# A change to a kernel

A Trainium2 kernel in raw Bass. Each change is traced through the code before it is run; then its result is given, and at the end why.

## The inputs

From the reference program:

~~~python
kernel_name = 'mk_xattn_ffn_d2_seqx_r8_52d185'
~~~

The reference program's inputs, by name, type and shape:

~~~text
x: float32 [4, 256, 256]
ctx_512: float32 [4, 256, 64]
mask_SxS2_bk1: bool [256, 256]
mask_BxS2_bf0: bool [4, 256]
L0_xattn_Wq: float32 [2048, 256]
L0_xattn_w_kc_q: float32 [16, 128, 192]
L0_xattn_w_kc_kv: float32 [16, 128, 64]
L0_xattn_W_qr: float32 [16, 192, 64]
L0_xattn_W_kr: float32 [16, 64, 64]
L0_xattn_Wo: float32 [256, 2048]
L0_ffn_w_fc: float32 [1024, 256]
L0_ffn_w_proj: float32 [256, 1024]
L1_xattn_Wq: float32 [64, 64]
L1_xattn_bq: float32 [64]
L1_xattn_Wk: float32 [64, 64]
L1_xattn_bk: float32 [64]
L1_ffn_w_router: float32 [256]
L1_ffn_b_router: float32 []
L1_ffn_norm1_w: float32 [256]
L1_ffn_wv: float32 [256, 256]
L1_ffn_bv: float32 [256]
L1_ffn_wo: float32 [256, 256]
L1_ffn_norm2_w: float32 [256]
L1_ffn_w_gate: float32 [256, 704]
L1_ffn_w_up: float32 [256, 704]
L1_ffn_w_down: float32 [704, 256]
~~~

## The kernel

This version passes the check below. Parts that the changes do not touch are left out, as marked.

~~~python
from contextlib import ExitStack
import concourse.bass as bass
from concourse import mybir
ALU = mybir.AluOpType
ACT = mybir.ActivationFunctionType
AX = mybir.AxisListType.X
F32 = mybir.dt.float32
F32R = mybir.dt.float32r
BF16 = mybir.dt.bfloat16
U16 = mybir.dt.uint16
U8 = mybir.dt.uint8
ABSMAX = bass.bass_isa.ReduceOp.absmax
P = 128
B, S, D = 4, 256, 256
TOK = B * S
NT = TOK // P
DK = D // P
H, K, DC, DCQ, R = 16, 128, 64, 192, 64
PAIRS = H // 2
RT = 2 * DCQ // P
CH = 512
FF0 = 4 * D
# ... lines 23 to 27 left out
MASKED = -1.5e38
NUNIT = 2 * B
SLOTS = 12
OUT_BANK = (0, 7, 2, 1, 3, 4, 5, 6)
EARLY = 3
PREPS = 4
PROBS = 3
QK_AFTER = (4, 6, 11, 13)
QSTEPS = 2 * RT
ALLQ = PAIRS * QSTEPS
GROUPS = 2 * PAIRS
HALF = DCQ // 2
Q_BANK = (0, 1, 3, 4, 5, 6)
PIECE = 512
W8_PIECES = 2 * DK * FF0 // PIECE
C_WQ = 0
C_KCQ = C_WQ + 2 * D
C_KCKV = C_KCQ + 2 * DCQ
C_WO = C_KCKV + 2 * DC
C_QR = C_WO + 2 * D
C_KR = C_QR + 2 * DCQ
BLOB = C_KR + P
NBLOB = 2
A_ID = 0
A_CT = A_ID + P
A_ST = A_CT + S
A_CN = A_ST + S
A_SN = A_CN + 2 * DC
CA = A_SN + 2 * DC
B_CQ = 0
B_SQ = B_CQ + RT * S
CB = B_SQ + RT * S
M_N1, M_N2, M_BV, M_BQ, M_BK, M_BR = 0, 2, 4, 6, 7, 8
CM = 9
def build(nc, x, ctx_t, ctx_n, blob, const_a, const_b, wq1_t, wk1_t, attn_mask, key_mask,
          w_fc_t, w_proj_t, small, w_router, wv_t, wo, w_gate, w_up, w_down, out):
    with ExitStack() as ctx:
        def sb(name, shape, dt=F32):
            return ctx.enter_context(nc.sbuf_tensor(name, shape, dt))
        def sem(name):
            return ctx.enter_context(nc.semaphore(name))
# ... lines 69 to 85 left out
        sm = sb("sm", [P, CM])
        wfc8 = sb("wfc8", [P, DK, FF0], BF16)
        wpr8 = sb("wpr8", [P, FT0, D], BF16)
        bf_m = sb("bf_m", [P, 2, TOK], BF16)
        ident16 = sb("ident16", [P, P], BF16)
# ... lines 91 to 117 left out
        with ExitStack() as loop_only:
            def part(name, shape, dt=F32R):
                return loop_only.enter_context(nc.sbuf_tensor(name, shape, dt))
# ... lines 121 to 130 left out
        wvs = sb("wvs", [P, DK, D])
        wos = sb("wos", [P, DK, D])
# ... lines 133 to 157 left out
        wvo = cb[:, 0:DK * D].rearrange("p (a b) -> p a b", a=DK)
        bvo = cb[:, DK * D:(DK + 1) * D]
        bvb = cb[:, (DK + 1) * D:(DK + 1) * D + DK * P].rearrange("p (a b) -> p a b", a=DK)
        bank = [ctx.enter_context(nc.psum_tensor(f"bank{i}", [P, 512], F32)) for i in range(8)]
        pq, pu, pT, pW = bank[0], bank[2], bank[4], bank[7]
        pS, pV = [bank[1], bank[3]], [bank[5], bank[6]]
        def fold_bank(f, i):
            return bank[i] if f == 0 and i < 3 else pW
        d_x, d_ca, d_cb, d_ctx, d_small, d_mask = (sem(n) for n in
                                                    ("d_x", "d_ca", "d_cb", "d_ctx", "d_small", "d_mask"))
        d_router, d_x2 = sem("d_router"), sem("d_x2")
        d_blob = [sem(f"d_blob{i}") for i in range(NBLOB)]
        d_wqk1, d_fc, d_pr, d_ffn1, d_wvo, d_out = (sem(n) for n in
                                                    ("d_wqk1", "d_fc", "d_pr", "d_ffn1", "d_wvo", "d_out"))
# ... lines 172 to 184 left out
        rot_ready, joined, rope_high = sem("rot_ready"), sem("joined"), sem("rope_high")
# ... lines 186 to 193 left out
        wmax_here, wscale_ready, wcast_ready, w8_ready = (sem(n) for n in
                                                         ("wmax_here", "wscale_ready", "wcast_ready", "w8_ready"))
# ... lines 196 to 207 left out
        vo_ready, vo_copied = sem("vo_ready"), sem("vo_copied")
        bvb_ready, wgu_ready = sem("bvb_ready"), sem("wgu_ready")
        res_ready, h_ready, ssq_ready = sem("res_ready"), sem("h_ready"), sem("ssq_ready")
        h2_ready = sem("h2_ready")
        gate_ready, silu_ready, act_ready = sem("gate_ready"), sem("silu_ready"), sem("act_ready")
        down_ready, y_ready, base_ready = sem("down_ready"), sem("y_ready"), sem("base_ready")
# ... lines 214 to 217 left out
        def w_view(f, start, n, parts=2):
            return wb[f % NBLOB][:, start:start + parts * n].rearrange("p (h n) -> p h n", h=parts)
        def w1_parts_of(w, i, folded):
            quarters = folded[:, 0:2 * DCQ].rearrange("p (u n) -> p u n", u=2)
            return ((w[:, i, 0:2 * P].rearrange("p (u n) -> p u n", u=2), quarters[:, :, 0:P]),
                    (w[:, i, 2 * P:3 * P].rearrange("p (u n) -> p u n", u=2), quarters[:, :, P:DCQ]))
        def w8_piece(j):
            half, lo = j // (W8_PIECES // 2), j % (W8_PIECES // 2) * PIECE
            dst = (wfc8, wpr8)[half][:].rearrange("p a b -> p (a b)")
            return half, (wst, wst2)[half][:, lo:lo + PIECE], dst[:, lo:lo + PIECE], \
                bf_m[:].rearrange("p a t -> p (a t)")[:, j % 4 * PIECE:(j % 4 + 1) * PIECE]
        def q_bank(m):
            return bank[Q_BANK[m]] if m < QSTEPS else pq
        def rots(n):
            if n == 1:
                return [cT[:, PAIRS - 3 + i, :].rearrange("p (a s) -> p a s", a=2) for i in range(3)]
            return [rot_low[:], rot_up[:], rot_z[:]]
        def hbuf(t):
            return big[:, 0:2, :].rearrange("p a (t d) -> p (a t) d", d=D)[:, t, :]
        def atbuf(t):
            return big[:, 2:4, :].rearrange("p a (t d) -> p (a t) d", d=D)[:, t, :]
        def res_bank(t):
            return bank[t]
        def silu(n):
            return tails[0][:, n % 2, 0, :]
        def gatedT(ft, lo, n):
            m = min(P, FF1 - ft * P)
            return [tails[0][:, 0, 1:3, :], tails[0][:, 1, 1:3, :], tails[1][:, 0, 0:2, :], tails[1][:, 1, 0:2, :],
                    big[:, 4:5, :].rearrange("p a (b s) -> p (a b) s", b=2),
                    big[:, 5:6, :].rearrange("p a (b s) -> p (a b) s", b=2)][ft][0:m, lo // CH, lo % CH:lo % CH + n]
        block = ctx.enter_context(nc.Block())
        @block.sync
        def _(sp):
            x_v = x.rearrange("(t p) d -> p t d", p=P)
            sp.dma_start(xs[:, 0:4, :], x_v[:, 0:4, :]).then_inc(d_x, 16)
            sp.dma_start(xs[:, 4:8, :], x_v[:, 4:8, :]).then_inc(d_x2, 16)
            sp.dma_start(ca[:], const_a).then_inc(d_ca, 16)
            sp.dma_start(wb[0], blob[0]).then_inc(d_blob[0], 16)
            sp.dma_start(cb[:], const_b).then_inc(d_cb, 16)
            sp.dma_start(wb[1], blob[1]).then_inc(d_blob[1], 16)
            sp.dma_start(ctxT[:], ctx_t.rearrange("p (a t) -> p a t", a=2)).then_inc(d_ctx, 16)
            sp.dma_start(ctxn, ctx_n.rearrange("(t p) d -> p t d", p=P)).then_inc(d_ctx, 16)
            sp.dma_start(sm[:], small).then_inc(d_small, 16)
            sp.wait_ge(turned, 4)
            sp.dma_start(wst.rearrange("p (k f) -> p k f", k=DK),
                         w_fc_t.rearrange("(k p) f -> p k f", p=P)).then_inc(d_fc, 16)
            sp.wait_ge(kv_ready, 1)
            sp.dma_start(wst2.rearrange("p (k f) -> p k f", k=FT0),
                         w_proj_t.rearrange("(k p) f -> p k f", p=P)).then_inc(d_pr, 16)
            for f in range(NBLOB, PAIRS):
                sp.wait_ge(prep_ready, PREPS * (f - NBLOB + 1))
                sp.dma_start(wb[f % NBLOB], blob[f]).then_inc(d_blob[f % NBLOB], 16)
            sp.wait_ge(prep_ready, PREPS * PAIRS)
            sp.dma_start(wg, w_gate.rearrange("(k p) f -> p k f", p=P)).then_inc(d_ffn1, 16)
            sp.dma_start(wu, w_up.rearrange("(k p) f -> p k f", p=P)).then_inc(d_ffn1, 16)
            sp.wait_ge(scores_ready, NUNIT * PAIRS)
            sp.dma_start(ctx1[:], ctx_t[0:HK1, 0:TOK]).then_inc(ctx1_here, 16)
            sp.dma_start(wqk1[:, 0, :], wq1_t).then_inc(d_wqk1, 16)
            sp.dma_start(wqk1[:, 1, :], wk1_t).then_inc(d_wqk1, 16)
            sp.dma_start(mA[:], attn_mask.rearrange("(a p) s -> p a s", p=P)).then_inc(d_mask, 16)
            sp.dma_start(mK[:].rearrange("p b s -> p (b s)"),
                         key_mask.rearrange("(o b) s -> o (b s)", o=1).to_broadcast([P, TOK])).then_inc(d_mask, 16)
            sp.dma_start(wvs[:], wv_t.rearrange("(k p) f -> p k f", p=P)).then_inc(d_wvo, 16)
            sp.dma_start(wos[:], wo.rearrange("(k p) f -> p k f", p=P)).then_inc(d_wvo, 16)
            sp.dma_start(wr[:], w_router.rearrange("(o d) -> o d", o=1).to_broadcast([P, D])).then_inc(d_router, 16)
            full = FF1 // P
            sp.dma_start(wd[:, 0:full, :],
                         w_down[0:full * P, :].rearrange("(k p) f -> p k f", p=P)).then_inc(d_ffn1, 16)
            sp.dma_start(wd[0:FF1 - full * P, full, :], w_down[full * P:FF1, :]).then_inc(d_ffn1, 16)
            out_v = out.rearrange("(t p) d -> p t d", p=P)
            for t in range(NT):
                sp.wait_ge(y_ready, t + 1)
                sp.dma_start(out_v[:, t, :], qk1[:, t, :]).then_inc(d_out, 16)
            sp.wait_ge(d_out, 16 * NT)
        @block.gpsimd
        def _(pool):
            steps = [0]
            def in_order(ins):
                steps[0] += 1
                ins.then_inc(pool_step, 1)
                pool.wait_ge(pool_step, steps[0])
            def power(n, a, b, o):
                pool.wait_ge(variance_ready, n)
                pool.tensor_tensor(o, a, b, ALU.pow).then_inc(power_ready, 1)
# ... lines 302 to 307 left out
            def turn_keys(i, tab):
                t = ca[:, tab:tab + S].unsqueeze(1).to_broadcast([P, B, S])
                cv = ctxT[:, i, :].rearrange("p (b s) -> p b s", b=B)
                pool.tensor_tensor(cv, cv, t, ALU.mult).then_inc(kv_turned, 1)
            def join(n, z):
                pool.wait_ge(rot_ready, RT * n + 2 + z)
                low, up, rz = rots(n)
                if z:
                    pool.tensor_tensor(rz[:, 0, :], rz[:, 0, :], rz[:, 1, :], ALU.add).then_inc(joined, 1)
                else:
                    pool.tensor_tensor(low, low, up, ALU.add).then_inc(joined, 1)
            def norm_probs(n):
                pool.wait_ge(sum_turned, n + 1)
                p = prob[n % PROBS]
                pool.tensor_tensor(p[:], p[:], rinv[:, n % PROBS, :].unsqueeze(2).to_broadcast([P, 2, S]),
                                   ALU.mult).then_inc(normed, 1)
# ... lines 324 to 341 left out
            in_order(ins)
            in_order(pool.tensor_tensor(kv_rows, kv_rows, kt.rearrange("p b a d -> p (b a) d"), ALU.add))
            pool.memset(ones, 1.0)
            pool.memset(pad, 0.0).then_inc(kva_ready, 1)
            join(1, 1)
            for it in range(1, PAIRS + 1):
                for slot in range(SLOTS):
                    m = QSTEPS * it + slot // 2
                    if 2 <= slot <= NUNIT + 1:
                        norm_probs(NUNIT * (it - 1) + slot - 2)
                    if slot % 2 == 1 and m < ALLQ and m % RT:
                        join(m // RT, m % RT - 1)
            pool.wait_ge(d_mask, 32)
            in_order(pool.tensor_scalar(ktmp[:].rearrange("p (b s) -> p b s", b=B), mK[:], MASKED, None,
                                        ALU.mult))
            for b in range(B):
                mb = mbias[:, 2 * b:2 * b + 2, :]
                kb = ktmp[:, b * S:(b + 1) * S].unsqueeze(1).to_broadcast([P, 2, S])
                in_order(pool.tensor_scalar(mb, mA[:], MASKED, None, ALU.mult))
                ins = pool.tensor_tensor(mb, mb, kb, ALU.add)
            ins.then_inc(mbias_ready, 1)
            pool.wait_ge(d_small, 16)
            pool.wait_ge(rot_ready, ALLQ)
            for k in range(DK):
                in_order(pool.memset(bvb[:, k, :], 1.0))
                ins = pool.tensor_scalar(bvb[:, k, :], bvb[:, k, :], sm[:, M_BV + k:M_BV + k + 1], None, ALU.mult)
            ins.then_inc(bvb_ready, 1)
            def scale_rows(w):
                for k in range(DK):
                    ins = pool.tensor_scalar(w[:, k, :], w[:, k, :], sm[:, M_N2 + k:M_N2 + k + 1], None, ALU.mult)
                ins.then_inc(wgu_ready, 1)
            pool.wait_ge(d_ffn1, 64)
            scale_rows(wg)
            power(2, c_ve[:], minus_half[:], c_y[:])
            pool.wait_ge(inv_ready, 1)
            for t in range(NT):
                pool.tensor_scalar(xn[:, t, :], xs[:, t, :], negmean[:, t:t + 1], xscale[:, t:t + 1],
                                   ALU.add, ALU.mult).then_inc(v_ready, 1)
            scale_rows(wu)
            def powers(n, gr):
                lo, hi = gr * NT // 2, (gr + 1) * NT // 2
                power(n, c_ve[:, lo:hi], minus_half[:, lo:hi], c_y[:, lo:hi])
            for n, gr in ((3, 0), (4, 1), (5, 0), (6, 0), (7, 0), (8, 1), (9, 1), (10, 1)):
                powers(n, gr)
            pool.wait_ge(norm_ready, 3 * NT)
            pool.tensor_tensor(qk1[:], xs[:], xn[:], ALU.add).then_inc(base_ready, 1)
        @block.scalar
        def _(act):
            def turned_copy(first, dst, done, parts):
                for n, i in enumerate(parts):
                    act.wait_ge(turned, first + n + 1)
                    act.copy(dst[:, i % 2, (i // 2) * CH:(i // 2 + 1) * CH], bank[4 + i][:]).then_inc(done, 1)
            def fold_copy(f, i):
                pW = fold_bank(f, i)
                act.wait_ge(prep_ready, PREPS * f + i + 1)
                if i < 2:
                    for to, src in w1_parts_of(w1[f % 2][0], i, pW):
                        ins = act.copy(to, src)
                    ins.then_inc(w1_high, 1)
                elif i == 2:
                    act.copy(wqk[f % 2][0][:], pW[:, 0:RT * P]).then_inc(wqk_high, 1)
                else:
                    act.copy(wkvo[:, f, :], pW[:, 0:D]).then_inc(wkvo_ready, 1)
            fold_copy(0, 0)
            fold_copy(0, 1)
# ... lines 407 to 409 left out
            def rope_high_xy(n):
                act.wait_ge(joined, 2 * n + 1)
                if n >= 2:
                    act.wait_ge(u_ready, RT * (n - 2) + 2)
                act.copy(qr[n % 2][0][:, 0:2, :], rots(n)[0]).then_inc(rope_high, 1)
            def rope_high_z(n):
                act.wait_ge(joined, 2 * n + 2)
                if n >= 2:
                    act.wait_ge(u_ready, RT * (n - 2) + 3)
                act.copy(qr[n % 2][0][:, 2, :], rots(n)[2][:, 0, :]).then_inc(rope_high, 1)
            def u_copy(n):
                act.wait_ge(u_ready, RT * (n + 1))
                if n >= 2:
                    act.wait_ge(scores_ready, NUNIT // 2 * (n - 1))
                for h in range(2):
                    lo, hi = h * DC, (h + 1) * DC
                    ins = act.copy(uT[n % 2][lo:hi, h, :], pu[lo:hi, :])
                ins.then_inc(u_high, 1)
# ... lines 428 to 432 left out
            act.wait_ge(kv_ready, 1)
            act.copy(kvT[0][:], ktmp[:]).then_inc(kv_high, 1)
            rope_high_xy(1)
            u_copy(0)
            fold_copy(1, 2)
            fold_copy(1, 3)
            for it in range(1, PAIRS + 1):
                f, g = it, it - 1
                for slot in range(SLOTS):
                    m = QSTEPS * it + slot // 2
                    if 4 <= slot <= NUNIT + 3:
                        n = NUNIT * g + slot - 4
                        act.wait_ge(probsT_ready, n + 1)
                        if n >= 2:
                            act.wait_ge(pv_ready, n - 1)
                        act.copy(probT[n % 2][:].rearrange("p a s -> p (a s)"), pT[:]).then_inc(probsT_copied, 1)
                    if 1 <= slot <= NUNIT:
                        n = NUNIT * g + slot - 1
# ... lines 451 to 466 left out
                    if f + 1 < PAIRS and slot in (2, 4, 6, 8):
                        fold_copy(f + 1, slot // 2 - 1)
                    if 3 <= it < 3 + W8_PIECES // 2 and slot in (0, 11):
                        j = 2 * (it - 3) + slot // 11
                        half, src, _, step = w8_piece(j)
                        act.wait_ge(wscale_ready, 1)
                        if j >= 4:
                            act.wait_ge(w8_ready, j - 3)
                        act.activation(step, src, ACT.Abs, scale=wsi20[:, half:half + 1])
                        act.activation(src, src, ACT.Copy, scale=wsi[:, half:half + 1]).then_inc(wcast_ready, 1)
            def step_sizes(c):
                for t in range(4 * c, 4 * c + 4):
                    act.wait_ge(v_ready, t + 1)
                    act.activation(steps_x[:, t, :], xn[:, t, :], ACT.Abs, scale=2.0 ** 20).then_inc(m_ready, 1)
            def x8T_copies(c):
                act.wait_ge(x8T_ready, c + 1)
                for k in range(DK):
                    act.copy(x8T[:, k, c * CH:(c + 1) * CH],
                             bank[4 + 2 * c + k][:].bitcast(BF16)[:, 0:CH]).then_inc(x8T_copied, 1)
            def z_square(n):
                c, ft = n // FT0, n % FT0
                act.wait_ge(z_copied, n + 1)
                r = relu[:, ft, c * CH:(c + 1) * CH]
                act.activation(r, r, ACT.Square).then_inc(z2_ready, 1)
            act.wait_ge(d_small, 16)
            for i in range(2):
                for c in range(2):
                    n = 2 * i + c
                    act.wait_ge(qk_ready, n + 1)
                    act.activation(proj1[:, i, c * CH:(c + 1) * CH], bank[4 + n][0:HK1, :], ACT.Identity,
                                   bias=sm[0:HK1, M_BQ + i:M_BQ + i + 1]).then_inc(qk_copied, 1)
            step_sizes(0)
            step_sizes(1)
            x8T_copies(0)
            x8T_copies(1)
            for n in range(2 * FT0):
                z_square(n)
                if n in QK_AFTER:
                    b = QK_AFTER.index(n)
                    act.wait_ge(qk_ready, 4 + b + 1)
                    act.activation(qk1[:, 2 * b:2 * b + 2, :].rearrange("p a s -> p (a s)"), bank[4 + b][:], ACT.Copy,
                                   scale=float(HK1) ** -0.5).then_inc(qk_copied, 1)
            act.wait_ge(hscale_ready, 1)
            act.wait_ge(w8_ready, W8_PIECES)
            act.wait_ge(mbias_ready, 1)
            act.wait_ge(z2_ready, 2 * FT0)
            for t in range(NT):
                r = relu[:, :, t * P:(t + 1) * P]
                if t >= 3:
                    act.wait_ge(h8_ready, t - 2)
                m = hm[t % 3].rearrange("p (f s) -> p f s", f=FT0)
                act.activation(m, r, ACT.Copy, scale=sc[:, 1:2])
                v = hv[t % 3].rearrange("p (f s) -> p f s", f=FT0)
                act.activation(v, r, ACT.Copy, scale=sc[:, 0:1]).then_inc(square_ready, 1)
            for k in range(DK):
                act.wait_ge(vo_ready, k + 1)
                act.activation(wvo[:, k, :], bank[k][:, 0:D], ACT.Copy,
                               scale=sm[:, M_N1 + k:M_N1 + k + 1]).then_inc(vo_copied, 1)
            act.wait_ge(vo_ready, 3)
            act.copy(bvo, bank[2][:, 0:D]).then_inc(vo_copied, 1)
            def softmax(c):
                act.wait_ge(gated_ready, c + 1)
                for t in range(4 * c, 4 * c + 4):
                    act.activation(xn[:, t, :], xn[:, t, :], ACT.Exp, bias=c_m[:, t:t + 1],
                                   accum_out=ssq[:, t:t + 1]).then_inc(soft_ready, 1)
            softmax(0)
            turned_copy(4, tailT, turned_copied, (0, 1))
            def h_squares(c):
                for t in range(4 * c, 4 * c + 4):
                    act.wait_ge(h_ready, t + 1)
                    act.activation(mbias[:, t, :], hbuf(t), ACT.Square, accum_out=ssq[:, t:t + 1]).then_inc(ssq_ready, 1)
            h_squares(0)
# ... lines 539 to 553 left out
        def _(dve):
            steps = [0]
            def in_order(ins):
                steps[0] += 1
                ins.then_inc(dve_step, 1)
                dve.wait_ge(dve_step, steps[0])
            def newton(n, o, lo=0, hi=NT):
                y, w, ve = c_y[:, lo:hi], c_t[:, lo:hi], c_ve[:, lo:hi]
                dve.wait_ge(power_ready, n)
                in_order(dve.tensor_tensor(w, y, y, ALU.mult))
                in_order(dve.tensor_tensor(w, w, ve, ALU.mult))
                in_order(dve.tensor_scalar(w, w, -0.5, 1.5, ALU.mult, ALU.add))
                in_order(dve.tensor_tensor(o[:, lo:hi], y, w, ALU.mult))
            def aggregate(n, lo=0, hi=NT):
                for t in range(lo, hi):
                    ins = dve.bn_aggr(mv[:, t, :], stats[:, t, :])
                in_order(ins)
                dve.tensor_scalar(c_ve[:, lo:hi], mv[:, lo:hi, 1], 1e-5, None, ALU.add).then_inc(variance_ready, 1)
                dve.wait_ge(variance_ready, n)
            def statistics(n):
                aggregate(n)
                newton(n, rstd)
            def normalise(t):
                return dve.tensor_scalar(xn[:, t, :], xs[:, t, :], mv[:, t, 0:1], rstd[:, t:t + 1],
                                         ALU.subtract, ALU.mult)
            def w1_low(f, i):
                dve.wait_ge(w1_high, 2 * f + i + 1)
                for (to, src), (high, _) in zip(w1_parts_of(w1[f % 2][1], i, fold_bank(f, i)),
                                                w1_parts_of(w1[f % 2][0], i, fold_bank(f, i))):
                    ins = dve.tensor_tensor(to, src, high.bitcast(F32), ALU.subtract)
                ins.then_inc(w1_parts, 1)
            def wqk_low(f):
                dve.wait_ge(wqk_high, f + 1)
                dve.tensor_tensor(wqk[f % 2][1][:], fold_bank(f, 2)[:, 0:RT * P], wqk[f % 2][0][:].bitcast(F32),
                                  ALU.subtract).then_inc(wqk_parts, 1)
            def turned_low(i):
                dst = (i % 2, slice((i // 2) * CH, (i // 2 + 1) * CH))
                dve.wait_ge(turned_high, i + 1)
                dve.tensor_tensor(xnT[1][:, dst[0], dst[1]], bank[4 + i][:], xnT[0][:, dst[0], dst[1]].bitcast(F32),
                                  ALU.subtract).then_inc(turned_copied, 1)
            def tokens(ap):
                return ap.rearrange("p (b s) -> p b s", b=2)
            def angles(tab, r, lo=0, hi=P):
                return tab[lo:hi, r, :].unsqueeze(1).to_broadcast([hi - lo, 2, S])
            def rope(m):
# ... lines 599 to 610 left out
                else:
# ... lines 612 to 614 left out
                    for lo, to in ((0, DC), (DC, 0)):
                        ins = dve.tensor_tensor(tokens(rz[to:to + DC, 1, :]), tokens(src[lo:lo + DC, :]),
                                                angles(sinq, 2, lo, lo + DC), ALU.mult)
                ins.then_inc(rot_ready, 1)
            def rope_lows(n, half):
                dve.wait_ge(rope_high, 2 * n + half + 1)
                r = slice(0, 2) if half == 0 else slice(2, 3)
                src = rots(n)[0] if half == 0 else rots(n)[2][:, 0:1, :]
                dve.tensor_tensor(qr[n % 2][1][:, r, :], src, qr[n % 2][0][:, r, :].bitcast(F32),
                                  ALU.subtract).then_inc(rope_low, 1)
# ... lines 625 to 632 left out
            dve.wait_ge(d_ca, 16)
            dve.tensor_copy(ident16[:], ident).then_inc(ident16_ready, 1)
            for i in range(2):
                w1_low(0, i)
# ... lines 637 to 642 left out
            def u_low(n):
                dve.wait_ge(u_high, n + 1)
                for h in range(2):
                    lo, hi, other = h * DC, (h + 1) * DC, (1 - h) * DC
                    ins = dve.tensor_tensor(uT[n % 2][other:other + DC, h, :], pu[lo:hi, :],
                                            uT[n % 2][lo:hi, h, :].bitcast(F32), ALU.subtract)
                ins.then_inc(u_copied, 1)
# ... lines 650 to 666 left out
            for it in range(1, PAIRS + 1):
                f, g = it, it - 1
                for slot in range(SLOTS):
                    m = QSTEPS * it + slot // 2
                    if 1 <= slot <= NUNIT:
# ... lines 672 to 675 left out
                        dve.tensor_reduce(negmax[:, n % 2, :], pS[n % 2][:].rearrange("p (a s) -> p a s", a=2), AX, ALU.max,
                                          negate=True).then_inc(max_ready, 1)
                    if 2 <= slot <= NUNIT + 1:
                        n = NUNIT * g + slot - 2
# ... lines 680 to 706 left out
                    if it == 2 and slot == 10:
                        dve.wait_ge(wmax_turned, 1)
                        in_order(dve.tensor_reduce(wcol[:], pW[:, 0:P], AX, ALU.max))
                        dve.tensor_scalar(wdiag[:], ident[:, 0:2], wcol[:], None, ALU.mult).then_inc(wdiag_ready, 1)
                    if it == 3 and slot == 0:
                        dve.wait_ge(wmax_here, 1)
                        in_order(dve.tensor_scalar(ws[:], pW[:, P:P + 2], 1.0 / FP8_MAX, 1e-6, ALU.mult, ALU.max))
                        in_order(dve.reciprocal(wsi[:], ws[:]))
                        dve.tensor_scalar(wsi20[:], wsi[:], 2.0 ** 20, None, ALU.mult).then_inc(wscale_ready, 1)
                    if 3 <= it < 4 + W8_PIECES // 2 and slot in (1, 3):
                        j = 2 * (it - 3) - (slot == 1)
                        if 0 <= j < W8_PIECES:
# ... lines 719 to 722 left out
                            dve.scalar_tensor_tensor(out=dst, in0=step, scalar=1.5 * 2.0 ** 14, in1=src,
                                                     op0=ALU.max, op1=ALU.subtract).then_inc(w8_ready, 1)
            for t in range(NT):
                dve.wait_ge(attn_ready, t + 1)
# ... lines 727 to 747 left out
            in_order(dve.reciprocal(sc[:, 3:4], sc[:, 2:3]))
            dve.wait_ge(w8_ready, W8_PIECES)
            dve.tensor_scalar(xscale[:], rstd[:], sc[:, 3:4], None, ALU.mult).then_inc(inv_ready, 1)
            for t in range(NT):
                dve.wait_ge(m_ready, t + 1)
# ... lines 753 to 779 left out
            def x2_tile(t):
                dve.wait_ge(mlp_ready, t + 1)
                dve.scalar_tensor_tensor(out=xs[:, t, :], in0=bank[4 + t % 4][:, 0:D], scalar=sc[:, 2:3],
                                         in1=xs[:, t, :], op0=ALU.mult, op1=ALU.add).then_inc(x2_ready, 1)
                dve.wait_ge(x2_ready, t + 1)
                return dve.bn_stats(stats[:, t, :], xs[:, t, :])
            half = NT // 2
            groups = ((0, half), (half, NT))
            def gate_scores(gr):
                for t in range(*groups[gr]):
                    dve.scalar_tensor_tensor(out=xn[:, t, :], in0=xs[:, t, :], scalar=mv[:, t, 0:1], in1=qk1[:, t, :],
                                             op0=ALU.subtract, op1=ALU.mult).then_inc(norm_ready, 1)
            def mask_scores(gr):
                lo, hi = groups[gr]
                newton(3 + gr, rstd, lo, hi)
                dve.wait_ge(norm_ready, NT + hi)
                for t in range(lo, hi):
                    ins = dve.scalar_tensor_tensor(out=xn[:, t, :], in0=xn[:, t, :], scalar=rstd[:, t:t + 1],
                                                   in1=mbias[:, t, :], op0=ALU.mult, op1=ALU.add)
                in_order(ins)
            def largest(gr):
                lo, hi = groups[gr]
                dve.tensor_reduce(c_m[:, lo:hi], xn[:, lo:hi, :], AX, ALU.max, negate=True).then_inc(gated_ready, 1)
            def x3_tiles(gr):
                lo, hi = groups[gr]
                dve.wait_ge(soft_ready, hi)
                in_order(dve.reciprocal(c_r[:, lo:hi], ssq[:, lo:hi]))
                for t in range(lo, hi):
                    dve.scalar_tensor_tensor(out=xs[:, t, :], in0=xn[:, t, :], scalar=c_r[:, t:t + 1],
                                             in1=xs[:, t, :], op0=ALU.mult, op1=ALU.add).then_inc(x3_ready, 1)
                for t in range(lo, hi):
                    dve.wait_ge(x3_ready, t + 1)
                    ins = dve.bn_stats(stats[:, t, :], xs[:, t, :])
                in_order(ins)
                aggregate(5 + 3 * gr, lo, hi)
            def norm_tiles(gr):
                lo, hi = groups[gr]
                newton(5 + 3 * gr, rstd, lo, hi)
                for t in range(lo, hi):
                    normalise(t).then_inc(norm_ready, 1)
                in_order(dve.tensor_tensor(c_ve[:, lo:hi], rstd[:, lo:hi], rstd[:, lo:hi], ALU.mult))
                in_order(dve.tensor_tensor(c_ve[:, lo:hi], c_ve[:, lo:hi], mv[:, lo:hi, 1], ALU.mult))
                dve.tensor_scalar(c_ve[:, lo:hi], c_ve[:, lo:hi], 1e-6, None, ALU.add).then_inc(variance_ready, 1)
            def h_tiles(gr):
                newton(6 + 3 * gr, r1, *groups[gr])
                dve.wait_ge(vo_copied, 3)
                dve.wait_ge(norm_ready, 2 * NT + groups[gr][1])
                for t in range(*groups[gr]):
                    dve.wait_ge(res_ready, t + 1)
                    in_order(dve.scalar_tensor_tensor(out=atbuf(t), in0=res_bank(t)[:, 0:D], scalar=r1[:, t:t + 1],
                                                      in1=bvo, op0=ALU.mult, op1=ALU.add))
                    dve.tensor_tensor(hbuf(t), atbuf(t), xn[:, t, :], ALU.add).then_inc(h_ready, 1)
            def h_square(gr):
                lo, hi = groups[gr]
                dve.wait_ge(ssq_ready, hi)
                dve.tensor_scalar(c_ve[:, lo:hi], ssq[:, lo:hi], 1.0 / D, 1e-6, ALU.mult,
                                  ALU.add).then_inc(variance_ready, 1)
            def h2_tiles(gr):
                lo, hi = groups[gr]
                dve.wait_ge(variance_ready, 7 + 3 * gr)
                newton(7 + 3 * gr, r2, lo, hi)
                for t in range(lo, hi):
                    dve.tensor_scalar(hbuf(t), hbuf(t), r2[:, t:t + 1], None, ALU.mult).then_inc(h2_ready, 1)
            for t in range(NT + 2):
                if t < NT:
# ... lines 845 to 905 left out
        def _(pe):
            def turn(n, src, ready, per, parts):
                for i in parts:
                    c, k = i // 2, i % 2
                    for t in range(4):
                        if k == 0:
                            pe.wait_ge(ready, per + 4 * c + t + 1)
                        ins = pe.transpose(bank[4 + i][:, t * P:(t + 1) * P], src(4 * c + t)[:, k * P:(k + 1) * P], ident)
                    ins.then_inc(turned, 1)
            def product(o, a, b, start, stop):
                pe.matmul(o, a[0], b[0], start=start, stop=False)
                pe.matmul(o, a[0], b[1], start=False, stop=False)
                return pe.matmul(o, a[1], b[0], start=False, stop=stop)
# ... lines 919 to 948 left out
            def latent_q(m):
# ... lines 950 to 954 left out
                if m > QSTEPS:
                    pe.wait_ge(rot_ready, m)
                elif m == QSTEPS:
                    pe.wait_ge(rot_ready, 1)
                for k in range(DK):
                    ins = product(q_bank(m)[:], [w[:, k, r * P:(r + 1) * P] for w in w1[f % 2]],
                                  [w[:, k, c * CH:(c + 1) * CH] for w in xnT], k == 0, k == DK - 1)
                ins.then_inc(q_ready, 1)
            def latent_u(n, r):
                f = n // 2
                pe.wait_ge(rope_low, 2 * n + r // 2 + 1)
                if r == 0:
                    pe.wait_ge(wqk_parts, f + 1)
                    if n:
                        pe.wait_ge(u_copied, n)
                product(pu[:], [w[:, r * P:(r + 1) * P] for w in wqk[f % 2]],
                        [w[:, r, :] for w in qr[n % 2]], r == 0, r == RT - 1).then_inc(u_ready, 1)
            def scores(g, k):
# ... lines 973 to 977 left out
                else:
                    pe.wait_ge(rot_ready, 2 + n)
                for st in range(2):
                    at = (b % 2) * S + st * P
# ... lines 982 to 985 left out
            def turn_probs(g, k):
                n = NUNIT * g + k
                pe.wait_ge(normed, n + 1)
                if n:
                    pe.wait_ge(probsT_copied, n)
                else:
                    pe.wait_ge(rot_ready, QSTEPS)
                for lt in range(2):
                    for st in range(2):
                        ins = pe.transpose(pT[:, lt * S + st * P:lt * S + (st + 1) * P],
                                           prob[n % PROBS][:, st, lt * P:(lt + 1) * P], ident)
                ins.then_inc(probsT_ready, 1)
            def context(g, k):
                b, h = k // 2, k % 2
                n = NUNIT * g + k
                pe.wait_ge(probsT_copied, n + 1)
                if h == 0 and B * g + b >= 2:
                    pe.wait_ge(cT_copied, B * g + b - 1)
                for lt in range(2):
                    ins = pe.matmul(pV[b % 2][:, 0:S], kva[:, (2 * (2 * b + lt) + 1 - h) * DC:(2 * (2 * b + lt) + 1 - h) * DC + P],
                                    probT[n % 2][:, lt, :], start=(h == 0 and lt == 0), stop=(h == 1 and lt == 1))
                ins.then_inc(pv_ready, 1)
            def project(t, f):
                return pe.matmul(bank[OUT_BANK[t]][:, 0:D], cT[:, f, t * P:(t + 1) * P], wkvo[:, f, :],
                                 start=(f == 0), stop=(f == PAIRS - 1))
# ... lines 1011 to 1027 left out
            for it in range(1, PAIRS + 1):
                f, g = it, it - 1
                for slot in range(SLOTS):
# ... lines 1031 to 1044 left out
                    if it == PAIRS and 1 <= slot:
                        for n in range(2 * slot - 2, min(2 * slot, EARLY * (PAIRS - 1))):
                            t, pair = n // (PAIRS - 1), n % (PAIRS - 1)
                            if n == 0:
                                pe.wait_ge(cT_copied, B * (PAIRS - 1))
                                pe.wait_ge(rot_ready, ALLQ)
                                pe.wait_ge(wkvo_ready, PAIRS)
                            if t == 2:
# ... lines 1053 to 1064 left out
                    if it == 2 and slot == 11:
                        pe.wait_ge(wdiag_ready, 1)
                        pe.matmul(pW[:, P:P + 2], ones, wdiag[:], start=True, stop=True).then_inc(wmax_here, 1)
                    if 3 <= slot <= NUNIT + 2:
                        turn_probs(g, slot - 3)
            pe.wait_ge(wkvo_ready, PAIRS)
            for t in range(NT):
                pe.wait_ge(cT_copied, B * (PAIRS - 1) + t // 2 + 1)
                if t == EARLY:
                    pe.wait_ge(probs_ready, NUNIT * PAIRS)
                    pe.wait_ge(probsT_copied, NUNIT * PAIRS)
                for f in range(PAIRS):
                    if t >= EARLY or f == PAIRS - 1:
                        ins = project(t, f)
                ins.then_inc(attn_ready, 1)
            pe.wait_ge(x1_ready, NT)
            def largest_everywhere(n, w):
                pe.wait_ge(pad_ready, n)
                pe.transpose(bank[n - 1][:, 0:P], pad, ident).then_inc(turned_max, 1)
                pe.wait_ge(cast_ready, n)
                pe.matmul(bank[n + 1][:, 0:w], ones, cast[:, 0:w], start=True, stop=True).then_inc(everywhere, 1)
            def turn_x8(c):
                for t in range(4 * c, 4 * c + 4):
                    pe.wait_ge(x8_ready, t + 1)
                    for k in range(DK):
                        ins = pe.transpose(bank[4 + 2 * c + k][:].bitcast(BF16)[:, t % 4 * P:(t % 4 + 1) * P],
                                           x8[:, t, k * P:(k + 1) * P], ident16[:])
                ins.then_inc(x8T_ready, 1)
            def expand(n):
                c, ft = n // FT0, n % FT0
                if ft == 0:
                    pe.wait_ge(x8T_copied, 2 * c + 2)
                if n >= 4:
                    pe.wait_ge(z_copied, n - 3)
                for k in range(DK):
                    ins = pe.matmul(bank[n % 4][:], wfc8[:, k, ft * P:(ft + 1) * P],
                                    x8T[:, k, c * CH:(c + 1) * CH], start=(k == 0), stop=(k == DK - 1))
                ins.then_inc(z_ready, 1)
            pe.wait_ge(d_wqk1, 32)
            pe.wait_ge(ctx1_here, 16)
            for i in range(2):
                for c in range(2):
                    pe.matmul(bank[4 + 2 * i + c][0:HK1, :], wqk1[:, i, :], ctx1[:, c * CH:(c + 1) * CH],
                              start=True, stop=True).then_inc(qk_ready, 1)
            largest_everywhere(1, 2)
            pe.wait_ge(qk_copied, 4)
            pe.wait_ge(ident16_ready, 1)
            turn_x8(0)
            turn_x8(1)
            pe.wait_ge(w8_ready, W8_PIECES)
            pe.wait_ge(inv_ready, 1)
            for n in range(2 * FT0):
                expand(n)
                if n + 2 in QK_AFTER:
                    b = QK_AFTER.index(n + 2)
                    if b == 2:
                        pe.wait_ge(x8T_copied, 4)
                    for a in range(2):
                        t = 2 * b + a
                        ins = pe.matmul(bank[4 + b][:, a * S:(a + 1) * S], proj1[:, 0, t * P:(t + 1) * P],
                                        proj1[:, 1, b * S:(b + 1) * S], start=True, stop=True)
                    ins.then_inc(qk_ready, 1)
            largest_everywhere(2, 4)
            pe.wait_ge(qk_copied, 8)
            pe.wait_ge(d_wvo, 32)
            pe.wait_ge(hscale_ready, 1)
            for m in range(DK):
                for k in range(DK):
                    ins = pe.matmul(bank[m][:, 0:D], wvs[:, k, m * P:(m + 1) * P], wos[:, k, :],
                                    start=(k == 0), stop=(k == DK - 1))
                ins.then_inc(vo_ready, 1)
            pe.wait_ge(bvb_ready, 1)
            for k in range(DK):
                ins = pe.matmul(bank[2][:, 0:D], bvb[:, k, :], wos[:, k, :], start=(k == 0), stop=(k == DK - 1))
            ins.then_inc(vo_ready, 1)
            for t in range(NT):
                pe.wait_ge(h8_ready, t + 1)
                if t >= 4:
                    pe.wait_ge(x2_ready, t - 3)
                for ft in range(FT0):
                    ins = pe.matmul(bank[4 + t % 4][:, 0:D], h8[:, ft, t * P:(t + 1) * P], wpr8[:, ft, :],
                                    start=(ft == 0), stop=(ft == FT0 - 1))
                ins.then_inc(mlp_ready, 1)
            def turn_norm(c):
                turn(1, lambda t: xn[:, t, :], norm_ready, 2 * NT, (2 * c, 2 * c + 1))
            def attend(c):
                pe.wait_ge(turned_copied, 6 + 4 * c)
                for t in range(4 * c, 4 * c + 4):
                    for k in range(DK):
                        ins = pe.matmul(res_bank(t)[:, 0:D], tailT[:, k, t * P:(t + 1) * P], wvo[:, k, :],
                                        start=(k == 0), stop=(k == DK - 1))
                    ins.then_inc(res_ready, 1)
            pe.wait_ge(x2_ready, NT)
            pe.wait_ge(vo_copied, 3)
            turn_norm(0)
            attend(0)
            pe.wait_ge(wgu_ready, 2)
            turn(2, hbuf, h2_ready, 0, (0, 1))
            pe.wait_ge(h_ready, 4)
            for n in range(2 * FT1):
                c, ft = n // FT1, n % FT1
                if ft == 0:
                    pe.wait_ge(turned_copied, 8 + 4 * c)
                m = min(P, FF1 - ft * P)
                if n >= 2:
                    pe.wait_ge(act_ready, n - 1)
                for w, bk in ((wg, bank[2 * (n % 2)]), (wu, bank[2 * (n % 2) + 1])):
                    for k in range(DK):
                        ins = pe.matmul(bk[0:m, :], w[:, k, ft * P:ft * P + m], tailT[:, k, c * CH:(c + 1) * CH],
                                        start=(k == 0), stop=(k == DK - 1))
                ins.then_inc(gate_ready, 1)
# ... lines 1176 to 1179 left out
                if n == 4:
                    turn(2, hbuf, h2_ready, 0, (2, 3))
            for t in range(NT):
                pe.wait_ge(act_ready, FT1 * (t // 4 + 1))
# ... lines 1184 to 1194 left out
    def sincos(dim):
        expo = np.arange(0, dim, 2, dtype=np.float32) / np.float32(dim)
        inv = (1 / (10000.0 ** expo.astype(np.float64)).astype(np.float32)).astype(np.float32)
        f = np.repeat(np.arange(S, dtype=np.float32)[:, None] * inv[None, :], 2, axis=1).astype(np.float64)
        return np.sin(f).astype(np.float32), np.cos(f).astype(np.float32)
# ... lines 1200 to 1213 left out
def kernel(x, ctx_512, mask_SxS2_bk1, mask_BxS2_bf0, L0_xattn_Wq, L0_xattn_w_kc_q, L0_xattn_w_kc_kv,
# ... lines 1215 to 1224 left out
    def paired(w):
        return w.reshape(PAIRS, 2, w.shape[1], w.shape[2]).transpose(0, 2, 1, 3).reshape(PAIRS, w.shape[1], -1)
    wq = paired(a(L0_xattn_Wq).reshape(H, K, D))
    wo_t = paired(a(L0_xattn_Wo).T.reshape(H, K, D))
    def diagonal(w):
        heads = w.reshape(PAIRS, 2, w.shape[1], w.shape[2])
        o = np.zeros((PAIRS, 2, w.shape[1], 2, w.shape[2]), np.float32)
        for h in range(2):
            o[:, h, :, h, :] = heads[:, h]
        return o.reshape(PAIRS, 2 * w.shape[1], 2 * w.shape[2])
# ... lines 1235 to 1258 left out
    args = {name: nc.dram_tensor(f"in_{name}", v.shape, mybir.dt.from_np(v.dtype), kind="ExternalInput").ap()
            for name, v in arrays.items()}
    out = nc.dram_tensor("out", (TOK, D), F32, kind="ExternalOutput").ap()
# ... lines 1262 to 1265 left out
~~~

## The check

Each version is built for the chip and then run in the instruction-level simulator with its race detector on. The run must end, and the outputs must be finite and agree with the reference within bounds. A version can fail by a data race, a semaphore race, a deadlock, NaN or inf, wrong values, a read of memory that it has not written, or a refusal by the build. The simulator fills memory that was never written with NaN and refuses most reads of bytes that still belong to an earlier tile. The race detector takes semaphore waits and drains, with what follows from them, as order. Queue order serves between TensorE's matmuls and transposes, except in the row-tile case below; on another engine it does not order a compute instruction's write after an earlier compute instruction's read, whatever the distance. It also counts as data races, when nothing orders them, two engines on one PSUM bank and 32-partition quadrant, reads included; two matmuls from different row tiles of one tiling mode into one bank and quadrant; and two Pool instructions in which different Q7 cores both read or both write the same 16 partitions, the cores being counted from each operand's start partition. A wait on an engine's compute instruction covers its earlier compute instructions. Most reads of SBUF or PSUM bytes last written under another tensor's name are refused, padding included.

## Change 1, to the kernel above

~~~diff
--- before.py
+++ after.py
@@ -238,6 +238,8 @@
             return big[:, 2:4, :].rearrange("p a (t d) -> p (a t) d", d=D)[:, t, :]
         def res_bank(t):
             return bank[t]
+        def vo_bank(i):
+            return (bank[1][:, 0:D], bank[3][:, 0:D], bank[1][:, D:2 * D])[i]
         def silu(n):
             return tails[0][:, n % 2, 0, :]
         def gatedT(ft, lo, n):
@@ -351,6 +353,12 @@
                         norm_probs(NUNIT * (it - 1) + slot - 2)
                     if slot % 2 == 1 and m < ALLQ and m % RT:
                         join(m // RT, m % RT - 1)
+            pool.wait_ge(d_small, 16)
+            pool.wait_ge(rot_ready, ALLQ)
+            for k in range(DK):
+                in_order(pool.memset(bvb[:, k, :], 1.0))
+                ins = pool.tensor_scalar(bvb[:, k, :], bvb[:, k, :], sm[:, M_BV + k:M_BV + k + 1], None, ALU.mult)
+            ins.then_inc(bvb_ready, 1)
             pool.wait_ge(d_mask, 32)
             in_order(pool.tensor_scalar(ktmp[:].rearrange("p (b s) -> p b s", b=B), mK[:], MASKED, None,
                                         ALU.mult))
@@ -360,12 +368,6 @@
                 in_order(pool.tensor_scalar(mb, mA[:], MASKED, None, ALU.mult))
                 ins = pool.tensor_tensor(mb, mb, kb, ALU.add)
             ins.then_inc(mbias_ready, 1)
-            pool.wait_ge(d_small, 16)
-            pool.wait_ge(rot_ready, ALLQ)
-            for k in range(DK):
-                in_order(pool.memset(bvb[:, k, :], 1.0))
-                ins = pool.tensor_scalar(bvb[:, k, :], bvb[:, k, :], sm[:, M_BV + k:M_BV + k + 1], None, ALU.mult)
-            ins.then_inc(bvb_ready, 1)
             def scale_rows(w):
                 for k in range(DK):
                     ins = pool.tensor_scalar(w[:, k, :], w[:, k, :], sm[:, M_N2 + k:M_N2 + k + 1], None, ALU.mult)
@@ -384,6 +386,7 @@
             for n, gr in ((3, 0), (4, 1), (5, 0), (6, 0), (7, 0), (8, 1), (9, 1), (10, 1)):
                 powers(n, gr)
             pool.wait_ge(norm_ready, 3 * NT)
+            pool.wait_ge(h2_ready, NT)
             pool.tensor_tensor(qk1[:], xs[:], xn[:], ALU.add).then_inc(base_ready, 1)
         @block.scalar
         def _(act):
@@ -495,6 +498,12 @@
                     act.wait_ge(qk_ready, n + 1)
                     act.activation(proj1[:, i, c * CH:(c + 1) * CH], bank[4 + n][0:HK1, :], ACT.Identity,
                                    bias=sm[0:HK1, M_BQ + i:M_BQ + i + 1]).then_inc(qk_copied, 1)
+            for k in range(DK):
+                act.wait_ge(vo_ready, k + 1)
+                act.activation(wvo[:, k, :], vo_bank(k), ACT.Copy,
+                               scale=sm[:, M_N1 + k:M_N1 + k + 1]).then_inc(vo_copied, 1)
+            act.wait_ge(vo_ready, 3)
+            act.copy(bvo, vo_bank(2)).then_inc(vo_copied, 1)
             step_sizes(0)
             step_sizes(1)
             x8T_copies(0)
@@ -518,12 +527,6 @@
                 act.activation(m, r, ACT.Copy, scale=sc[:, 1:2])
                 v = hv[t % 3].rearrange("p (f s) -> p f s", f=FT0)
                 act.activation(v, r, ACT.Copy, scale=sc[:, 0:1]).then_inc(square_ready, 1)
-            for k in range(DK):
-                act.wait_ge(vo_ready, k + 1)
-                act.activation(wvo[:, k, :], bank[k][:, 0:D], ACT.Copy,
-                               scale=sm[:, M_N1 + k:M_N1 + k + 1]).then_inc(vo_copied, 1)
-            act.wait_ge(vo_ready, 3)
-            act.copy(bvo, bank[2][:, 0:D]).then_inc(vo_copied, 1)
             def softmax(c):
                 act.wait_ge(gated_ready, c + 1)
                 for t in range(4 * c, 4 * c + 4):
@@ -1078,6 +1081,9 @@
                         ins = project(t, f)
                 ins.then_inc(attn_ready, 1)
             pe.wait_ge(x1_ready, NT)
+            def keep_busy(n, spare):
+                for _ in range(n):
+                    pe.matmul(bank[spare][:], ident16[:], wfc8[:, 0, 0:CH], start=True, stop=True)
             def largest_everywhere(n, w):
                 pe.wait_ge(pad_ready, n)
                 pe.transpose(bank[n - 1][:, 0:P], pad, ident).then_inc(turned_max, 1)
@@ -1085,6 +1091,8 @@
                 pe.matmul(bank[n + 1][:, 0:w], ones, cast[:, 0:w], start=True, stop=True).then_inc(everywhere, 1)
             def turn_x8(c):
                 for t in range(4 * c, 4 * c + 4):
+                    if t:
+                        keep_busy(2, 3)
                     pe.wait_ge(x8_ready, t + 1)
                     for k in range(DK):
                         ins = pe.transpose(bank[4 + 2 * c + k][:].bitcast(BF16)[:, t % 4 * P:(t % 4 + 1) * P],
@@ -1106,13 +1114,26 @@
                 for c in range(2):
                     pe.matmul(bank[4 + 2 * i + c][0:HK1, :], wqk1[:, i, :], ctx1[:, c * CH:(c + 1) * CH],
                               start=True, stop=True).then_inc(qk_ready, 1)
+            pe.wait_ge(d_wvo, 32)
+            for m in range(DK):
+                for k in range(DK):
+                    ins = pe.matmul(vo_bank(m), wvs[:, k, m * P:(m + 1) * P], wos[:, k, :],
+                                    start=(k == 0), stop=(k == DK - 1))
+                ins.then_inc(vo_ready, 1)
             largest_everywhere(1, 2)
+            pe.wait_ge(bvb_ready, 1)
+            pe.wait_ge(vo_copied, 1)
+            for k in range(DK):
+                ins = pe.matmul(vo_bank(2), bvb[:, k, :], wos[:, k, :], start=(k == 0), stop=(k == DK - 1))
+            ins.then_inc(vo_ready, 1)
+            pe.wait_ge(w8_ready, W8_PIECES)
+            keep_busy(10, 3)
             pe.wait_ge(qk_copied, 4)
             pe.wait_ge(ident16_ready, 1)
             turn_x8(0)
             turn_x8(1)
-            pe.wait_ge(w8_ready, W8_PIECES)
             pe.wait_ge(inv_ready, 1)
+            pe.wait_ge(vo_copied, 3)
             for n in range(2 * FT0):
                 expand(n)
                 if n + 2 in QK_AFTER:
@@ -1126,18 +1147,11 @@
                     ins.then_inc(qk_ready, 1)
             largest_everywhere(2, 4)
             pe.wait_ge(qk_copied, 8)
-            pe.wait_ge(d_wvo, 32)
             pe.wait_ge(hscale_ready, 1)
-            for m in range(DK):
-                for k in range(DK):
-                    ins = pe.matmul(bank[m][:, 0:D], wvs[:, k, m * P:(m + 1) * P], wos[:, k, :],
-                                    start=(k == 0), stop=(k == DK - 1))
-                ins.then_inc(vo_ready, 1)
-            pe.wait_ge(bvb_ready, 1)
-            for k in range(DK):
-                ins = pe.matmul(bank[2][:, 0:D], bvb[:, k, :], wos[:, k, :], start=(k == 0), stop=(k == DK - 1))
-            ins.then_inc(vo_ready, 1)
+            keep_busy(10, 3)
             for t in range(NT):
+                if t:
+                    keep_busy(6, 3)
                 pe.wait_ge(h8_ready, t + 1)
                 if t >= 4:
                     pe.wait_ge(x2_ready, t - 3)
@@ -1155,10 +1169,11 @@
                                         start=(k == 0), stop=(k == DK - 1))
                     ins.then_inc(res_ready, 1)
             pe.wait_ge(x2_ready, NT)
-            pe.wait_ge(vo_copied, 3)
+            keep_busy(50, 3)
             turn_norm(0)
             attend(0)
             pe.wait_ge(wgu_ready, 2)
+            keep_busy(18, 7)
             turn(2, hbuf, h2_ready, 0, (0, 1))
             pe.wait_ge(h_ready, 4)
             for n in range(2 * FT1):
~~~

### Trace

**Step 1. The diff in order.**
- Adds `vo_bank(i)`: bank 1 columns 0:256, bank 3 columns 0:256, bank 1 columns 256:512.
- Pool: the `bvb` block, with its `d_small` and `rot_ready` waits, moves ahead of the `d_mask` block.
- Pool: the last add gains `pool.wait_ge(h2_ready, NT)`.
- ScalarE: the three `vo_copied` copies move from after the `hm`/`hv` loop to after the `proj1` copies, and read `vo_bank`.
- TensorE: adds `keep_busy(n, spare)`, which writes all 512 columns of `bank[spare]` from `ident16` and `wfc8`.
- TensorE: `turn_x8` gains `keep_busy(2, 3)` for t > 0.
- TensorE: the vo products move before and after `largest_everywhere(1, 2)`. The `d_wvo`, `bvb_ready` and `w8_ready` waits move with them. `vo_copied` 1 and `vo_copied` 3 waits appear, with `keep_busy(10, 3)` between them.
- TensorE: the old vo block goes; `keep_busy(10, 3)` comes before the down projection's loop and `keep_busy(6, 3)` inside it, for t > 0.
- TensorE: the late `vo_copied` 3 wait gives way to `keep_busy(50, 3)`; `keep_busy(18, 7)` precedes `turn(2, ...)`.

**Step 2. Pool's move of `bvb`.** Is `cb` still being read as rope tables when `bvb` is written? The block keeps `pool.wait_ge(rot_ready, ALLQ)` and `pool.wait_ge(d_small, 16)`. The memset is followed through `in_order`, so the scale reads finished bytes. Nothing in the block needs the masks, and `d_mask` comes from DMAs that do not wait for Pool's mask block. The move closes on those waits.

**Step 3. The `h2_ready` wait on Pool.** Could it block a power that DVE needs to reach `h2_ready` 8? The last pair, (10, 1), is issued by `powers(n, gr)` before the wait, and `newton(7 + 3 * gr, ...)` with gr = 1 needs exactly power 10. After the wait only the `qk1` add remains. No cycle appears in the printed lines.

**Step 4. Early vo products: inputs and bank ownership.** `pe.wait_ge(d_wvo, 32)` covers both weight DMAs. Banks 1 and 3 last held projection tiles t = 3 and t = 4 through `OUT_BANK`; `pe.wait_ge(x1_ready, NT)` stands before. The DVE reading lines are partly left out, and the wait is the existing one for those banks. `wvo` and `bvo` lie in `cb`: TensorE waited `rot_ready` ALLQ before its early projections, so `vo_ready` carries the end of the rope reads to ScalarE. The scale operand `sm` is covered by `act.wait_ge(d_small, 16)`.

**Step 5. Does the new ScalarE order deadlock?** ScalarE must reach `vo_ready` 3 before `step_sizes`. TensorE's third product needs `pad_ready` 1, `cast_ready` 1, `bvb_ready` 1 and `vo_copied` 1. `vo_copied` 1 needs only `vo_ready` 1, which comes after m = 0. `step_sizes` needs `v_ready`, which follows `inv_ready` on Pool; that is downstream of the first maximum, not upstream. No cycle is seen.

**Step 6. Bank 1, first and third products.** TensorE: m = 0 writes bank 1 columns 0:256, `vo_ready` = 1. ScalarE, k = 0, waits 1, reads bank 1, `vo_copied` = 1. TensorE waits `vo_copied` 1 before the two matmuls into columns 256:512. Thus the same-bank read ends before the new write. `largest_everywhere(1, 2)` in between uses banks 0 and 2 only. ScalarE's third copy waits `vo_ready` 3. Bank 1 closes here.

**Step 7. Bank 3, the second product, against the first `keep_busy`.** TensorE: m = 1 writes bank 3 columns 0:256, `vo_ready` = 2. ScalarE, k = 1:
`act.wait_ge(vo_ready, k + 1)` then `act.activation(wvo[:, k, :], vo_bank(k), ...).then_inc(vo_copied, 1)`,
which reads bank 3 and raises `vo_copied` to 2.

TensorE's next write to bank 3 is the first trip of `keep_busy(10, 3)`: `pe.matmul(bank[spare][:], ident16[:], wfc8[:, 0, 0:CH], start=True, stop=True)` covers columns 0:512 on 128 partitions. Which wait before it implies `vo_copied` 2?

The waits between the m = 1 product and that matmul are `pad_ready` 1, `cast_ready` 1, `bvb_ready` 1, `vo_copied` 1 and `w8_ready` W8_PIECES. `vo_copied` 1 means copy k = 0 is finished; it covers ScalarE's earlier instructions, and copy k = 1 is a later one. `w8_ready` is raised by DVE in the pair loop, whose ScalarE part (`wcast_ready`) precedes the vo copies. `bvb_ready` comes from Pool, whose block waits `d_small` and `rot_ready`. The pad and cast producers are on left-out lines, but the printed DVE wait on `vo_copied` is in `h_tiles`, far later, and every other printed ScalarE signal that could feed them precedes the copies. `qk_copied` 4 comes after `keep_busy`, and concerns copies before the vo ones anyway.

So bank 3's read by copy k = 1 and the dummy write are unordered. They meet on one bank, all four quadrants, and on the very bytes 0:256. The Trainium skill's PSUM page states that a TensorE write against a ScalarE read of one bank and quadrant collides, and has to be guarded by semaphore.

**Step 8. Is the guard supplied later in time?** `pe.wait_ge(vo_copied, 3)` is placed after `turn_x8(1)`. Between lie ten dummy matmuls and seven further `keep_busy(2, 3)` calls in `turn_x8` (t = 1 to 7). The `x8_ready` waits there may carry ScalarE's later progress through `m_ready`, but only for matmuls behind them; the ten come before all of those. ScalarE might finish k = 1 early during the maximum exchange, yet a short elapsed time is not an order, and the detector accepts only waits and drains.

**Step 9. Operands of the dummy matmul.** `ident16_ready` is waited after the ten matmuls. Is `ident16` written? DVE's `tensor_copy(ident16...)` precedes its w8 writes on the same engine, and `w8_ready` at its full count covers earlier DVE instructions. `wfc8` is covered by the same wait. Both operands are BF16 and the output is 512 fp32, one bank, so shapes are legal.

**Step 10. The remaining dummy writes.** After `largest_everywhere(2, 4)` bank 3 holds its four-column result; `pe.wait_ge(hscale_ready, 1)` stands before `keep_busy(10, 3)`, with the DVE read on left-out lines. The down projection uses banks 4 to 7, so bank 3 is free there. `keep_busy(50, 3)` precedes `attend(0)`, which rewrites bank 3 by TensorE in order. `keep_busy(18, 7)`: bank 7's last reader is x2 tile 7, closed by `pe.wait_ge(x2_ready, NT)`; `turn_norm(0)` uses banks 4 and 5.

Does the dropped late `vo_copied` wait matter? `pe.wait_ge(vo_copied, 3)` now stands before `expand`, earlier on the same queue, so `attend` is covered.

**Step 11. Weighing.** One fault stands: ScalarE's read of bank 3 for `wvo[:, 1, :]` against TensorE's first `keep_busy(10, 3)`, guarded only to `vo_copied` 1 where 2 would be needed. It lacks an order on every schedule. Semaphore counts and waits otherwise agree, and no cycle, unwritten read or illegal operand was found. The forecast is a reported data race on bank 3.

Verdict before the run: it fails with a data race (chance of passing: 6 in 100).

### Result

The version failed with a data race.

~~~text
PsumBankConflict: PSUM bank conflict (core 0): PE WRITE(bank3) and the earlier Activation READ(bank3) both use PSUM bank 3, partitions 0-31, and nothing orders them: the earlier instruction is Activation instruction #331 and engine PE is only synchronized with Activation instructions through #330.
Prior Instruction I-1112 : ACT Activation wait:S[vo_ready]>=2 out=[dt.float32@cb_set+256:[[1536, 128], [1, 256]]] in=[dt.float32@bank3_set:[[512, 128], [1, 256]], 0, dt.float32@sm_set+1:[[9, 128], [1, 1]], 0] func=ActivationFunctionType.Copy  update:S[vo_copied]++1
Current Instruction I-4491 :  PE Matmult wait:S[w8_ready]>=8 out=[dt.float32@bank3_set:[[512, 128], [1, 512]]] in=[dt.bfloat16@wfc8_set:[[2048, 128], [1, 512]], dt.bfloat16@ident16_set:[[128, 128], [1, 128]]] start_tensor_calc=True stop_tensor_calc=True tile_size=(128, 128) tile_position=(0, 0) 
~~~

## Trying a fix

Step 7 found this fault. Prior I-1112, with `vo_ready` >= 2, is copy k = 1, Activation #331; the count of 1 covers only #330. Current I-4491, with `w8_ready` >= 8, opens `keep_busy(10, 3)`. Raising the existing wait to 2 also precedes every later bank 3 write.

~~~diff
--- before.py
+++ after.py
@@ -1123,5 +1123,5 @@
             largest_everywhere(1, 2)
             pe.wait_ge(bvb_ready, 1)
-            pe.wait_ge(vo_copied, 1)
+            pe.wait_ge(vo_copied, 2)
             for k in range(DK):
                 ins = pe.matmul(vo_bank(2), bvb[:, k, :], wos[:, k, :], start=(k == 0), stop=(k == DK - 1))
~~~

Count 2 comes from copy k = 1, so its read of bank 3 ends before the first dummy write, and copy k = 0 is covered as before. That copy needs only `vo_ready` 2, raised before `largest_everywhere(1, 2)`, so no cycle appears. The remaining risk is a second conflict behind the first: the later dummy writes to banks 3 and 7 rest on `hscale_ready` and `x2_ready`, the former partly on left-out lines. A pass is likely. Chance of passing: 85 in 100.

The patched version passed the check.

The run confirms that `pe.wait_ge(vo_copied, 2)` removes the bank 3 conflict and exposes no second one; the patched version was not run on a chip. It cures the fault with slightly more order than needed: the third product, in bank 1, loses its overlap with copy k = 1. A second wait, for 2, could stand just before `keep_busy(10, 3)` instead, with the wait for 1 kept before the third product, which needs it for bank 1. "covers only #330" is false: it covers earlier ScalarE instructions too.

## Why change 1 failed

The deciding rule is on the Trainium skill's PSUM page: TensorE writing while ScalarE reads one bank and quadrant collides.

In the passing kernel the copies read banks 0, 1 and 2, and `pe.wait_ge(vo_copied, 3)` stood before `attend(0)` rewrote those banks.

On a chip an overlap would raise `PSUM_COLLISION` and give mostly wrong reads; even a late read would take dummy data into `wvo`.

The trace in hindsight. Step 7 decided the case, and its finding holds; only its "bytes 0:256" is wrong, since these are columns 0:256, or 1,024 bytes of fp32 in each partition. Step 8 correctly refused to count elapsed time as order.

Step 7 leaned on left-out producers of `pad_ready` and `cast_ready`; the message settles that they carry no order as far as the k = 1 copy. Step 4's DVE readers behind `x1_ready` and step 10's read before `hscale_ready` were also left out; the patched version's pass shows no fault there in the simulator. The pass likewise found none of the deadlocks that steps 3 and 5 ruled out.

To carry over. When a TensorE write, even a dummy one, is added on a PSUM bank and quadrant that another engine still reads, find the semaphore value that the last reader there raises, and check that a wait for at least that value, or another chain of waits, orders that read before the first such write.
